# A change to a kernel

A Trainium2 kernel in raw Bass. Each change is traced through the code before it is run; then its result is given, and at the end why.

## The inputs

From the reference program:

~~~python
kernel_name = 'mk_perceiver_d1_seqx_r4_71f5f1'
~~~

The reference program's inputs, by name, type and shape:

~~~text
x: float32 [8, 64, 1024]
ctx_4096: float32 [8, 1024, 1024]
L0_xattn_W_lin1: float32 [128, 512]
L0_xattn_b_lin1: float32 [128]
L0_xattn_W_lin2: float32 [128, 512]
L0_xattn_b_lin2: float32 [128]
L0_xattn_W_conv1: float32 [64, 128]
L0_xattn_W_conv2: float32 [128, 128]
L0_xattn_W_conv3: float32 [64, 256]
L0_attn_scales_q: float32 [8, 4096]
L0_attn_scales_k: float32 [8, 1024]
L0_attn_scales_v: float32 [8, 1024]
L0_attn_scales_o: float32 [32, 1024]
L0_attn_qw_q: int32 [1024, 4096]
L0_attn_qw_k: int32 [1024, 1024]
L0_attn_qw_v: int32 [1024, 1024]
L0_attn_qw_o: int32 [4096, 1024]
L0_ffn_W: float32 [1024, 1024]
L0_ffn_b: float32 [1024]
L0_ffn_A: float32 [1024, 32]
L0_ffn_Bmat: float32 [32, 1024]
L0_ffn_LiMEs: float32 [8, 32]
~~~

## The kernel

This version passes the check below. Parts that the changes do not touch are left out, as marked.

~~~python
from contextlib import ExitStack
import numpy as np
import concourse.bass as bass
from concourse import mybir
ALU = mybir.AluOpType
ACT = mybir.ActivationFunctionType
AX = mybir.AxisListType
F32, F16, BF16, I32 = mybir.dt.float32, mybir.dt.float16, mybir.dt.bfloat16, mybir.dt.int32
NP_BF16 = mybir.dt.np(BF16)
P = 128
B, C, N = 8, 64, 1024
M = 4
# ... lines 13 to 18 stand in the diff
        self.stage, self.sems = 0, []
        self.d_quant = nc.dram_tensor("d_quant", (3 * B, N), I32).ap()
        self.d_key = nc.dram_tensor("d_key", (2, B, M, N), F32).ap()
        self.d_feats = nc.dram_tensor("d_feats", (B, C, N), F32).ap()
        self.d_f = nc.dram_tensor("d_f", (B, C, N), F32).ap()
        self.d_g = nc.dram_tensor("d_g", (B, 8, M, 16, N), F16).ap()
        self.d_x1 = nc.dram_tensor("d_x1", (B * C, N), F32).ap()
class Counted:
    def __init__(self, eng, sem, start=0):
        self.eng, self.sem, self.start, self.n = eng, sem, start, 0
# ... lines 29 to 31 left out
    def then(self, ins):
        self.inc(ins)
        self.eng.wait_ge(self.sem, self.start + self.n)
# ... lines 35 to 37 left out
    def sb(name, shape, dt=F32):
        return ctx.enter_context(nc.sbuf_tensor(name + tag, shape, dt))
    def ps(name, shape, dt=F32):
        return ctx.enter_context(nc.psum_tensor(name + tag, shape, dt))
    def sem(name):
        k.sems.append(nc.alloc_semaphore(name + tag))
        return k.sems[-1]
    return sb, ps, sem
def curve_keys(k):
    nc = k.nc
    with ExitStack() as ctx:
        sb, ps, sem = placing(k, ctx)
# ... lines 50 to 83 left out
        with nc.Block() as block:
# ... lines 85 to 102 left out
            def _(pool):
                pool.iota(point[:, :], pattern=[[1, 64]], base=0, channel_multiplier=64).then_inc(s_point, 1)
                pool.memset(epsc[:, :], EPS).then_inc(s_eps, 1)
            @block.scalar
            def _(act):
                act.wait_ge(s_var, 1)
                act.wait_ge(s_eps, 1)
                act.activation(xstd[:, :], xmv[:, :, 1], ACT.Sqrt, bias=epsc[0:C, :]).then_inc(s_std, 1)
                for h in range(2):
                    act.wait_ge(s_f, 4 * h + 4)
                    act.dma_start(k.d_feats[4 * h:4 * h + 4].rearrange("b c n -> c b n"),
                                  k.F[0:C, 4 * h:4 * h + 4, :]).then_inc(s_fout, 16)
                act.wait_ge(s_fout, 32)
            @block.vector
            def _(v):
# ... lines 118 to 211 left out
                for b in range(B):
                    v.tensor_scalar(k.F[0:C, b, :], xs[:, b, :], xmv[:, b, 0:1], xrstd[:, b:b + 1],
                                    ALU.subtract, ALU.mult).then_inc(s_f, 1)
def curve_ranks(k):
# ... lines 216 to 218 left out
    with ExitStack() as ctx:
        sb, ps, sem = placing(k, ctx)
# ... lines 221 to 233 left out
        with nc.Block() as block:
# ... lines 235 to 249 left out
            def _(pe):
                pe.wait_ge(s_rows, 16)
                for h in range(2):
                    for n in range(NB):
                        last = pe.transpose(psT[:, h, n, :], rows[:, h, n * P:(n + 1) * P], k.id32[0:R, 0:R])
                last.then_inc(s_t, 1)
            @block.vector
            def _(v):
                v.wait_ge(s_t, 1)
                v.tensor_copy(own[:, 0, :, :], psT[:, 0, :, :].rearrange("p n r -> p r n")).then_inc(s_own, 1)
                v.tensor_scalar(own[:, 1, :, :], psT[:, 1, :, :].rearrange("p n r -> p r n"), -1.0, None,
                                ALU.mult).then_inc(s_own, 1)
                v.wait_ge(s_own, 2)
                own0 = own[:, 0, :, :].rearrange("p r n -> p (r n)")
                def step(r, t, i, n, wait):
                    if wait is not None:
                        v.wait_ge(s_sign, wait)
                    v.scalar_tensor_tensor(cmp[:, n % 4, :], wide[:, i, 0, :], own0[:, bass.ds(r * NB + n, 1)],
                                           wide[:, i, 1, :], ALU.subtract, ALU.add).then_inc(s_cmp, 1)
                for i in range(RING):
                    v.wait_ge(s_wide[i], 16)
                    for n in range(NB):
                        at = i * NB + n
# ... lines 273 to 281 left out
            def _(act):
                act.wait_ge(s_own, 2)
                own1 = own[:, 1, :, :].rearrange("p r n -> p (r n)")
                tot = total[:, :, :].rearrange("p r n -> p (r n)")
                with act.Fori(0, R) as r:
                    for n in range(NB):
                        act.wait_ge(s_cmp, r * NB + (n + 1))
                        act.activation(cmp[:, n % 4, :], cmp[:, n % 4, :], ACT.Sign, bias=own1[:, bass.ds(r * NB + n, 1)],
                                       accum_out=tot[:, bass.ds(r * NB + n, 1)]).then_inc(s_sign, 1)
                act.wait_ge(s_sign, R * NB)
                act.copy(cmp[:, 0, 0:1], cmp[:, 0, 0:1]).then_inc(s_tot, 1)
def split_features(k, src, centre, wd, O):
    nc = k.nc
    with ExitStack() as ctx:
        sb, ps, sem = placing(k, ctx)
# ... lines 297 to 301 left out
        s_hi = sem("s_hi")
# ... lines 303 to 312 left out
        with nc.Block() as block:
            @block.scalar
            def _(act):
                for b in range(B):
# ... lines 317 to 320 left out
                    act.copy(hi[:, b % 2, :], src[0:C, b, :]).then_inc(s_hi, 1)
# ... lines 322 to 326 left out
                act.copy(part(B - 1, 0), psC[(B - 1) % 2][:, :].rearrange("p (n o) -> p n o", o=O)).then_inc(s_chi, 1)
            @block.vector
            def _(v):
                def rest(b):
                    v.wait_ge(s_chi, b + 1)
                    v.tensor_tensor(part(b, 1), psC[b % 2][:, :].rearrange("p (n o) -> p n o", o=O), part(b, 0),
                                    ALU.subtract).then_inc(s_clo, 1)
                for b in range(B):
                    v.wait_ge(s_hi, b + 1)
# ... lines 336 to 338 left out
                    v.tensor_tensor(lo[:, b % 2, :], src[0:C, b, :], hi[:, b % 2, :],
                                    ALU.subtract).then_inc(s_lo, 1)
# ... lines 341 to 346 left out
            def _(pool):
                for b in range(B):
                    pool.wait_ge(s_lo, b + 1)
                    if b >= 2:
                        pool.wait_ge(s_dump[b % 2], 16 * (b // 2))
                        pool.wait_ge(s_c, b - 1)
                    pool.tensor_copy(both[:, b % 2, 0, :], hi[:, b % 2, :]).then_inc(s_both, 1)
                    pool.tensor_tensor(both[:, b % 2, 1, :], hi[:, b % 2, :], lo[:, b % 2, :],
                                       ALU.add).then_inc(s_both, 1)
            @block.sync
            def _(sp):
                for b in range(B):
                    sp.wait_ge(s_both, 2 * (b + 1))
                    sp.dma_start(k.d_f[b], both[:, b % 2, 1, :]).then_inc(s_dump[b % 2], 16)
                for u in range(2):
                    sp.wait_ge(s_dump[u], 16 * (B // 2))
# ... lines 363 to 381 left out
def gather(k):
    nc = k.nc
    with ExitStack() as ctx:
        sb, ps, sem = placing(k, ctx)
# ... lines 386 to 393 left out
        with nc.Block() as block:
            @block.vector
            def _(v):
                with v.Fori(0, B) as b:
                    for j in range(M * NB):
                        v.wait_ge(s_freehot, b * (M * NB) + (j + 1))
                        v.tensor_scalar(hot[:, j % 8, :], k.ramp[:, :], rank[:, bass.ds(b * (M * NB) + j, 1)], None,
                                        ALU.is_equal).then_inc(s_hot, 1)
            @block.tensor
            def _(pe):
                pe.sem_inc(s_freehot, 8)
                fT = k.fT[:, :, :, :].rearrange("p b n c -> p (b n c)")
                with pe.Fori(0, B) as b:
                    for m in range(M):
                        pe.wait_ge(s_freeps, b * M + (m + 1))
                        for n in range(NB):
                            pe.wait_ge(s_hot, b * (M * NB) + (m * NB + n + 1))
                            for h in range(2):
                                last = pe.matmul(psG[m % 2][:, 512 * h:512 * h + 512],
                                                 fT[:, bass.ds(b * (NB * P) + n * P, P)],
# ... lines 414 to 417 left out
            def _(act):
                act.sem_inc(s_freeps, 2)
                with act.Fori(0, B) as b:
                    for m in range(M):
                        act.wait_ge(s_freehot, b * (M * NB) + ((m + 1) * NB + 8))
                        act.wait_ge(s_sent[m], b * 16 + 16)
                        act.copy(out[:, m, :], psG[m % 2][:, :]).then_inc(s_freeps, 1)
                        act.wait_ge(s_freeps, b * M + (m + 3))
                        act.dma_start(k.d_g[bass.ds(b, 1), :, m, :, :].rearrange("o q c n -> (o q) c n"),
                                      out[:, m, :]).then_inc(s_sent[m], 16)
                for m in range(M):
                    act.wait_ge(s_sent[m], 16 * B + 16)
            @block.sync
            def _(sp):
                for m in range(M):
                    sp.sem_inc(s_sent[m], 16)
def combine_weights(k, layers):
# ... lines 435 to 441 stand in the diff
            win.append(sb(f"win{i}", [P, 2, P]))
            conv.append(sb(f"conv{i}", [P, O]))
            bias.append(sb(f"bias{i}", [P, 1]))
            psN.append(ps(f"psN{i}", [P, 2, O]))
            psD.append(ps(f"psD{i}", [P, 2 * O + 1]))
        with nc.Block() as block:
            @block.sync
            def _(sp):
                for i, (w_lin, w_win, w_conv, b_lin, _, _, _, _) in enumerate(layers):
                    sp.dma_start(lin[i][:, :], w_lin).then_inc(s_w, 16)
                    sp.dma_start(win[i][:, :, :], w_win.rearrange("c (k r) -> c k r", k=2)).then_inc(s_w, 16)
                    sp.dma_start(conv[i][:, :], w_conv).then_inc(s_w, 16)
                    sp.dma_start(bias[i][:, :], b_lin).then_inc(s_w, 16)
            @block.tensor
            def _(pe):
                pe.wait_ge(s_w, 16 * 4 * len(layers))
                for i, (_, _, _, _, O, _, _, _) in enumerate(layers):
                    for c in range(2):
                        pe.matmul(psN[i][:, c, :], win[i][:, c, :], conv[i][:, :], start=True, stop=True)
                    by_curve = lin[i][:, :].rearrange("c (h r m) -> c h m r", h=2, m=M)
                    for h in range(2):
                        for m in range(M):
                            pe.matmul(psD[i][0:C, h * O:(h + 1) * O], by_curve[:, h, m, :], conv[i][:, :],
                                      start=(m == 0), stop=(m == M - 1))
                    pe.matmul(psD[i][0:O, 2 * O:2 * O + 1], conv[i][:, :], bias[i][:, :], start=True, stop=True
                              ).then_inc(s_comb, 1)
            @block.scalar
# ... lines 469 to 478 stand in the diff
STEP = 64
WIN = 20
AW = 2 * (P + 2 * GP)
SPAN = STEP + 12
PAD = 5
# ... lines 484 to 498 stand in the diff
        mkr = sb("mkr", [3 * GP, 9, G * 4 * WIN], BF16)
        E = sb("E", [ROWS, 2, G * 2, WIN, 2], F32)
        top = sb("top", [ROWS, 2, G * 4], F32)
        tot = sb("tot", [ROWS, 2, G * 4], F32)
# ... lines 503 to 505 left out
        GWs = sb("GWs", [P, 2, 3, O], F32)
        stat = sb("stat", [O, STEPS, 2, 6], F32)
        psS = [ps(f"psS{i}", [P, 512]) for i in range(2)]
        psW = ps("psW", [P, 512])
        psA = ps("psA", [P, 2, 512])
        psY = ps("psY", [P, 2, 512])
        s_w = sem("s_w")
        s_load = [sem("s_load0"), sem("s_load1")]
        s_zero = sem("s_zero")
        s_pool = sem("s_pool")
        s_S = sem("s_S")
        s_sth = sem("s_sth")
        s_dve = sem("s_dve")
        s_sub = sem("s_sub")
        s_exp = sem("s_exp")
        s_A = sem("s_A")
        s_T = sem("s_T")
        s_AT = sem("s_AT")
        s_W = sem("s_W")
# ... lines 525 to 532 stand in the diff
        with nc.Block() as block:
            @block.sync
            def _(sp):
# ... lines 536 to 549 stand in the diff
                            at = flat[bass.ds(b * C + (32 * c + 16 * h), 16), :]
                            sp.dma_start(fr[64 * h:64 * h + 64, u, c, 0:N],
                                         bass.AP(tensor=at.tensor, offset=at.offset, ap=[[0, M], [N, 16], [1, N]])
                                         ).then_inc(s_load[u], 16)
                for u in range(2):
# ... lines 555 to 576 stand in the diff
                            fr[:, par, c, bass.ds(w, G * GP)].unsqueeze(2).to_broadcast([P, G * GP, KNN]),
                            ALU.subtract))
                    if first:
                        pool.wait_ge(s_pool, ch.start + ch.n)
# ... lines 581 to 598 stand in the diff
                        with pool.Fori(1, PER // 2) as q:
                            for u in range(2):
                                stage(b, par, 2 * q + u, u, False)
            @block.tensor
            def _(pe):
# ... lines 604 to 614 stand in the diff
                    pe.matmul(psS[u][0:ROWS, 0:NS], mkl[:, :], mk[:, bass.ds(at, NS)], start=True, stop=False)
                    for g in range(G):
                        for c in range(2):
                            for hl in range(2):
                                last = pe.matmul(psS[u][0:ROWS, 80 * g + 40 * c:80 * g + 40 * c + 40],
                                                 d16[:, u, c, GP * g:GP * g + GP, :],
                                                 sth[:, u, hl, c, GP * g:GP * g + WIN, :],
                                                 start=False, stop=(g == G - 1 and c == 1 and hl == 1))
                    last.then_inc(s_S, 1)
# ... lines 624 to 628 left out
                        last = pe.transpose(psA[:, g // 3, ROWS * (g % 3):ROWS * (g % 3) + ROWS],
                                            A[:, u, g // 2, P * (g % 2):P * (g % 2) + P], k.id32[0:ROWS, 0:ROWS])
                    last.then_inc(s_T, 1)
                def windows(n, u, first):
                    if not first:
# ... lines 634 to 642 stand in the diff
                    pe.wait_ge(s_GW, n + 1)
                    if not first:
                        pe.wait_ge(s_done, 4 * n)
                    for j, (p0, pn) in enumerate(((0, 4 * GP), (4 * GP, STEP - 4 * GP))):
                        for hl in range(2):
                            pe.matmul(psY[0:O, j, 0:pn * KNN], cf[:, bass.ds(n // 2 * (2 * O) + hl * O, O)],
                                      spread[:, u, p0 * KNN:(p0 + pn) * KNN], start=(hl == 0), stop=False)
                    for w in range(3):
                        cols = (2 * GP if w < 2 else STEP - 4 * GP) * KNN
                        at = 2 * ROWS * w if w < 2 else 0
                        last = pe.matmul(psY[0:O, w // 2, at:at + cols], GWs[:, u, w, :],
# ... lines 654 to 673 left out
                turn(STEPS - 2, 0, False)
                windows(STEPS - 1, 1, False)
                sums(STEPS - 2, 0, False)
                turn(STEPS - 1, 1, False)
# ... lines 678 to 691 stand in the diff
                    act.copy(AT[:, u, :].rearrange("p (j n) -> p j n", j=2), psA[:, :, 0:3 * ROWS]).then_inc(s_AT, 1)
                def exps(n, u):
                    act.wait_ge(s_sub, n + 1)
                    act.activation(E[:, u, :, :], E[:, u, :, :], ACT.Exp, scale=0.125).then_inc(s_exp, 1)
# ... lines 696 to 702 stand in the diff
                evacuate(0, 0)
                windows(2, 0)
                turned(0, 0)
                exps(1, 1)
# ... lines 707 to 720 left out
            @block.vector
            def _(v):
                v.memset(A[:, :, :, :], 0.0).then_inc(s_dve, 1)
                v.wait_ge(s_dve, 1)
# ... lines 725 to 731 stand in the diff
                    v.tensor_reduce(m, S, AX.X, ALU.max).then_inc(s_dve, 1)
                    v.wait_ge(s_dve, n * EV + 2)
                    v.tensor_tensor(e, S, m.unsqueeze(3).to_broadcast([ROWS, G * 2, 2, WIN]),
                                    ALU.subtract).then_inc(s_sub, 1)
                def collect(n):
                    v.wait_ge(s_Y, n + 3)
                    for j, (p0, pn) in enumerate(((0, 4 * GP), (4 * GP, STEP - 4 * GP))):
                        v.bn_stats(stat[:, :, j, :].rearrange("o n e -> o n e")[:, bass.ds(n, 1), :],
                                   psY[0:O, j, 0:pn * KNN]).then_inc(s_done, 1)
                        v.tensor_reduce(mh[:, bass.ds(n * STEP + p0, pn)],
                                        psY[0:O, j, 0:pn * KNN].rearrange("o (i a) -> o i a", a=KNN),
                                        AX.X, ALU.max).then_inc(s_done, 1)
                def weights(n, u, first):
                    v.wait_ge(s_exp, n + 1)
                    v.tensor_reduce(tot[:, u, :].rearrange("p (g h) -> p g h", h=2),
                                    E[:, u, :, :, :].rearrange("p g n h -> p g h n"), AX.X, ALU.add).then_inc(s_dve, 1)
# ... lines 748 to 753 left out
                    out = bass.AP(tensor=a.tensor, offset=a.offset,
                                  ap=[list(a.ap[0]), [AW // 2, G], [P // 2, 2], [1, 2 * WIN]])
                    r = inv[:, u, :]
                    r = bass.AP(tensor=r.tensor, offset=r.offset,
                                ap=[list(r.ap[0]), [2, G * 2], [0, WIN], [1, 2]])
                    v.tensor_tensor(out, E[:, u, :, :, :].rearrange("p g n h -> p (g n h)"), r,
                                    ALU.mult).then_inc(s_A, 1)
# ... lines 761 to 775 left out
def instance_norm(k, x, mv, hb, O):
    nc = k.nc
    with ExitStack() as ctx:
        sb, ps, sem = placing(k, ctx)
# ... lines 780 to 787 left out
        with nc.Block() as block:
            @block.scalar
            def _(act):
                act.wait_ge(s_var, 1)
                act.activation(std[0:O, :], var[0:O, :], ACT.Sqrt).then_inc(s_std, 1)
            @block.vector
            def _(v):
                ch = Counted(v, s_chain)
                v.tensor_scalar(var[0:O, :], mv[0:O, :, 1], EPS, None, ALU.add).then_inc(s_var, 1)
# ... lines 797 to 824 left out
    for _ in range(3):
# ... lines 826 to 847 left out
def points_out(k):
    nc = k.nc
    with ExitStack() as ctx:
        sb, ps, sem = placing(k, ctx)
# ... lines 852 to 862 left out
        with nc.Block() as block:
            @block.sync
            def _(sp):
                sp.dma_start(w3[:, :, :], k.given["w_conv3"].rearrange("(h p) o -> p h o", p=P)).then_inc(s_w3, 16)
                sp.dma_start(xin[:, :, :], k.given["x"].rearrange("b c n -> c b n")).then_inc(s_xin, 16)
                sp.wait_ge(s_xin, 16)
            @block.tensor
            def _(pe):
                pe.wait_ge(s_w3, 16)
                for b in range(B):
                    if b >= 2:
                        pe.wait_ge(s_ev, b - 1)
                    for h in range(2):
                        for c, src in enumerate((k.F, k.M2)):
                            last = pe.matmul(psH[b % 2][0:C, h, :], w3[:, c, :], src[:, b, 512 * h:512 * h + 512],
                                             start=(c == 0), stop=(c == 1))
                    last.then_inc(s_h, 1)
            @block.scalar
            def _(act):
                for b in range(B):
                    act.wait_ge(s_h, b + 1)
                    act.copy(x3[:, b, :].rearrange("c (h n) -> c h n", h=2), psH[b % 2][0:C, :, :]).then_inc(s_ev, 1)
            @block.vector
            def _(v):
                for b in range(B):
                    v.wait_ge(s_ev, b + 1)
                    for h in range(2):
                        v.bn_stats(st[:, b, h, :], x3[:, b, 512 * h:512 * h + 512]).then_inc(s_st, 1)
                v.wait_ge(s_st, 2 * B)
                for b in range(B):
                    v.bn_aggr(mv3[:, b, :], st[:, b, :, :])
# ... lines 894 to 896 left out
        with nc.Block() as block:
            @block.vector
            def _(v):
                for b in range(B):
                    v.tensor_tensor(x3[:, b, :], x3[:, b, :], xin[:, b, :], ALU.add).then_inc(s_add, 1)
            @block.sync
            def _(sp):
                for b in range(B):
                    sp.wait_ge(s_add, b + 1)
                    sp.dma_start(k.d_x1[C * b:C * b + C, :], x3[:, b, :]).then_inc(s_x1, 16)
                sp.wait_ge(s_x1, 16 * B)
TOK = B * C
TB = TOK // P
KC = N // P
def token_norm(k, X, xh, xl, load):
    nc = k.nc
    with ExitStack() as ctx:
        sb, ps, sem = placing(k, ctx)
        xn = sb("xn", [P, TB, N])
        st = sb("st", [P, TB, 2, 6])
        mv = sb("mv", [P, TB, 2])
# ... lines 918 to 929 left out
        s_hi = sem("s_hi")
        s_lo = sem("s_lo")
        with nc.Block() as block:
            @block.sync
            def _(sp):
                if load:
                    sp.dma_start(X[:, :, :], k.d_x1.rearrange("(t p) n -> p t n", p=P)).then_inc(s_x, 16)
            @block.vector
            def _(v):
# ... lines 939 to 945 left out
                for b in range(TB):
                    ch.inc(v.bn_aggr(mv[:, b, :], st[:, b, :, :]))
                v.wait_ge(s_chain, ch.n)
                v.tensor_scalar(var[:, :], mv[:, :, 1], EPS, None, ALU.add).then_inc(s_var, 1)
                v.wait_ge(s_std, 1)
                rsqrt(ch, v, r[:, :], t[:, :], std[:, :], var[:, :])
                for b in range(TB):
                    v.tensor_scalar(xn[:, b, :], X[:, b, :], mv[:, b, 0:1], r[:, b:b + 1],
                                    ALU.subtract, ALU.mult).then_inc(s_xn, 1)
                for c in range(KC):
                    v.wait_ge(s_hi, c + 1)
                    v.tensor_tensor(xl[:, c, :], psX[c % 4][:, :, :].rearrange("p t n -> p (t n)"), xh[:, c, :],
                                    ALU.subtract).then_inc(s_lo, 1)
            @block.scalar
            def _(act):
                act.wait_ge(s_var, 1)
                act.activation(std[:, :], var[:, :], ACT.Sqrt).then_inc(s_std, 1)
                for c in range(KC):
                    act.wait_ge(s_T, c + 1)
                    act.copy(xh[:, c, :], psX[c % 4][:, :, :].rearrange("p t n -> p (t n)")).then_inc(s_hi, 1)
            @block.tensor
            def _(pe):
                pe.wait_ge(s_xn, TB)
                for c in range(KC):
                    if c >= 4:
                        pe.wait_ge(s_lo, c - 3)
                    for b in range(TB):
                        last = pe.transpose(psX[c % 4][:, b, :], xn[:, b, c * P:(c + 1) * P], k.id32[:, :])
# ... lines 974 to 980 stand in the diff
            ch.then(v.tensor_copy(dst[p], src[p]))
            ch.then(v.tensor_tensor(src[p], src[p], dst[p], ALU.subtract))
        last = v.tensor_copy(dst[p], src[p])
        if p < 2:
            ch.then(last)
    last.then_inc(done, 1)
def attention(k, xh, xl, ctxh, ctxl):
    nc = k.nc
    with ExitStack() as ctx:
        sb, ps, sem = placing(k, ctx)
# ... lines 991 to 996 left out
        with ExitStack() as scales:
# ... lines 998 to 1001 left out
            s_zero = sem1("s_zero")
            s_sc = sem1("s_sc")
            s_chain = sem1("s_chain")
            with nc.Block() as block:
                @block.sync
                def _(sp):
                    sp.dma_start(k.pick[:, :, :], k.given["c_pick"]).then_inc(s_pick, 16)
                    parts = [k.given["sq"][:, 1024 * i:1024 * i + 1024] for i in range(4)] + [k.given["sk"], k.given["sv"]]
                    for i, src in enumerate(parts):
                        if i:
                            sp.wait_ge(s_sc, i)
                        for p in range(3):
                            sp.dma_start(raw[32 * p:32 * p + KC, :], src).then_inc(s_raw, 16)
                    sp.wait_ge(s_pick, 16)
                @block.gpsimd
                def _(pool):
                    pool.memset(sc[:, :, :], 0.0).then_inc(s_zero, 1)
                @block.vector
                def _(v):
                    v.wait_ge(s_zero, 1)
# ... lines 1022 to 1059 left out
        s_hi = sem("s_hi")
# ... lines 1061 to 1067 left out
        s_S = sem("s_S")
# ... lines 1069 to 1080 left out
        with nc.Block() as block:
            @block.sync
            def _(sp):
                def load(g, half):
                    c = slice(half * (KC // 2), (half + 1) * (KC // 2))
                    sp.dma_start(qw[:, half, :, :], k.given["qw_q"].rearrange("(c p) n -> p c n", p=P)
                                 [:, c, bass.ds(g * QC, QC)]).then_inc(s_wq[half], 16)
                    for i, w in enumerate((k.given["qw_k"], k.given["qw_v"])):
                        sp.dma_start(kvw[:, half, :, HD * i:HD * i + HD], w.rearrange("(c p) n -> p c n", p=P)
                                     [:, c, bass.ds(g * HD, HD)]).then_inc(s_wq[half], 16)
# ... lines 1091 to 1099 left out
            def _(pe):
# ... lines 1101 to 1127 left out
                def scores(g, h, first):
# ... lines 1129 to 1139 left out
                    last.then_inc(s_S, 1)
# ... lines 1141 to 1184 left out
            def _(v):
                def dequant(g, j, first=False):
# ... lines 1187 to 1193 left out
                    v.scalar_tensor_tensor(wt[:, j % 2, 0:w], (qw if o == 0 else kvw)[:, half, c % (KC // 2), :], 8.0,
                                           psB[j % 2][:, 0:w], ALU.subtract, ALU.mult).then_inc(s_deq, 1)
                def rotate(g, n, first):
# ... lines 1197 to 1206 left out
                    v.tensor_tensor(rs[H:P, n % 2, :, :], x[0:H], tb[0:H], ALU.mult).then_inc(s_rope, 1)
                def soften(g, h):
                    v.wait_ge(s_S, 2 * g + (h + 1))
                    v.tensor_reduce(top[:, h, :], psS[:, :, :], AX.X, ALU.max).then_inc(s_soft, 1)
                    v.wait_ge(s_soft, 6 * g + (h + 1))
                    v.tensor_tensor(Pr[:, h, :, :], psS[:, :, :], top[:, h, :].unsqueeze(2).to_broadcast([P, B, C]),
                                    ALU.subtract).then_inc(s_sub, 1)
                def probabilities(g, h):
                    v.wait_ge(s_exp, 2 * g + (h + 1))
                    v.tensor_reduce(tot[:, h, :], Pr[:, h, :, :], AX.X, ALU.add).then_inc(s_soft, 1)
# ... lines 1217 to 1219 left out
                    v.tensor_tensor(Pr[:, h, :, :], Pr[:, h, :, :], inv[:, h, :].unsqueeze(2).to_broadcast([P, B, C]),
                                    ALU.mult).then_inc(s_prob, 1)
# ... lines 1222 to 1255 left out
            def _(act):
                def high(g, u, j):
                    c, o, w = block_of(j)
                    act.wait_ge(s_deq, g * NBLK + (j + 1))
                    act.copy(wh[:, u, c, o:o + w], wt[:, j % 2, 0:w]).then_inc(s_hi, 1)
                def head(g, u, ahead):
# ... lines 1262 to 1267 left out
                    act.mul(vT[:, :], psP[1][:, :], 1 / WSCALE).then_inc(s_vT, 1)
                    some(2)
                    act.wait_ge(s_tr, 3 * g + 1)
                    act.copy(V[:, :, :], psT[:, :, :]).then_inc(s_V, 1)
# ... lines 1272 to 1276 left out
                    for h in range(2):
                        act.wait_ge(s_tr, 3 * g + (h + 2))
                        act.copy(PT[:, h, :, :], psT[:, :, :]).then_inc(s_PT, 1)
# ... lines 1280 to 1294 left out
            def _(pool):
                def low(g, u, j):
                    c, o, w = block_of(j)
                    pool.wait_ge(s_hi, g * NBLK + (j + 1))
                    pool.tensor_tensor(wl[:, u, c, o:o + w], wt[:, j % 2, 0:w], wh[:, u, c, o:o + w],
                                       ALU.subtract).then_inc(s_lo, 1)
                def add(g, n, first):
                    if n == 0 and not first:
                        pool.wait_ge(s_S, 2 * g)
                    pool.wait_ge(s_rope, g * ROT + (n + 1))
                    pool.tensor_tensor(kr[:, :, :] if n == 0 else qr[:, :, n - 1, :], rc[:, n % 2, :, :],
                                       rs[:, n % 2, :, :], ALU.add).then_inc(s_qk, 1)
# ... lines 1307 to 1324 left out
def out_projection(k, X, ctxh, ctxl):
    nc = k.nc
    with ExitStack() as ctx:
        sb, ps, sem = placing(k, ctx)
        OCT, W, HALF = 8, 512, NH
# ... lines 1330 to 1332 left out
        zero = sb("zero", [P, W], F16)
# ... lines 1334 to 1344 left out
        s_hi = sem("s_hi")
# ... lines 1346 to 1348 left out
        s_zero = sem("s_zero")
# ... lines 1350 to 1361 left out
        with nc.Block() as block:
            @block.sync
            def _(sp):
                for p in range(3):
                    sp.dma_start(raw[32 * p:32 * p + NH, :], k.given["so"]).then_inc(s_raw, 16)
                sp.dma_start(X[:, :, :], k.d_x1.rearrange("(t p) n -> p t n", p=P)).then_inc(s_xin, 16)
                wo = k.given["qw_o"].rearrange("(h p) n -> p h n", p=P)
                for o in range(8):
                    if o >= 2:
                        sp.wait_ge(s_deq, OCT * (o - 1))
                    sp.dma_start(ow[:, o % 2, :, :], wo[:, o % 4 * OCT:o % 4 * OCT + OCT, o // 4 * W:o // 4 * W + W]
                                 ).then_inc(s_ow[o % 2], 16)
            @block.tensor
            def _(pe):
                pickf = k.pick[:, :, :].rearrange("r h n -> r (h n)")
                cf = [c[:, :, :].rearrange("p h n -> p (h n)") for c in (ctxh, ctxl)]
                pe.sem_inc(s_mm, AHEAD)
# ... lines 1379 to 1398 left out
                pe.wait_ge(s_zero, 1)
# ... lines 1400 to 1404 left out
            def _(v):
                ch = Counted(v, s_chain)
                v.sem_inc(s_x, 1)
                v.wait_ge(s_zero, 2)
# ... lines 1409 to 1411 left out
                def each(hf, q, i, J):
# ... lines 1413 to 1416 left out
                    v.scalar_tensor_tensor(wt[:, i % AHEAD, :], ow[:, i // OCT, i % OCT, :], 8.0, psB[i % 2][:, :],
                                           ALU.subtract, ALU.mult).then_inc(s_deq, 1)
                def end(hf):
                    v.wait_ge(s_half, hf + 1)
                    for b in range(TB):
                        x = X[:, b, bass.ds(hf * W, W)]
                        v.scalar_tensor_tensor(x, psO[b][:, :], 1 / WSCALE, x, ALU.mult, ALU.add).then_inc(s_x, 1)
# ... lines 1424 to 1426 left out
            def _(act):
                def each(hf, q, i, J):
                    act.wait_ge(s_deq, J + 1)
                    act.wait_ge(s_mm, J + 1)
                    act.copy(wh[:, i % AHEAD, :], wt[:, i % AHEAD, :]).then_inc(s_hi, 1)
                blocks(act, each)
            @block.gpsimd
            def _(pool):
                pool.memset(zero[:, :], 0.0).then_inc(s_zero, 1)
                pool.memset(sc[:, :], 0.0).then_inc(s_zero, 1)
                pool.sem_inc(s_lo, AHEAD)
                def each(hf, q, i, J):
                    pool.wait_ge(s_hi, J + 1)
                    pool.tensor_tensor(wl[:, i % AHEAD, :], wt[:, i % AHEAD, :], wh[:, i % AHEAD, :],
                                       ALU.subtract).then_inc(s_lo, 1)
                blocks(pool, each)
NE, RANK = 8, 32
def feed_forward(k, X, xh, xl):
    nc = k.nc
    with ExitStack() as ctx:
        sb, ps, sem = placing(k, ctx)
# ... lines 1448 to 1463 left out
        one = sb("one", [P, 16])
# ... lines 1465 to 1472 left out
        s_w = [sem("s_w0"), sem("s_w1")]
        s_hi = sem("s_hi")
# ... lines 1475 to 1494 left out
        with nc.Block() as block:
            @block.sync
            def _(sp):
# ... lines 1498 to 1502 left out
                for c in range(KC):
                    if c >= 2:
                        sp.wait_ge(s_lo, c - 1)
                    sp.dma_start(w[:, c % 2, 0:N], k.given["ffn_WT"][c * P:(c + 1) * P, :]).then_inc(s_w[c % 2], 16)
                    sp.dma_start(w[:, c % 2, N:WA], k.given["ffn_A"][c * P:(c + 1) * P, :]).then_inc(s_w[c % 2], 16)
# ... lines 1508 to 1513 left out
            def _(act):
                for c in range(KC):
                    act.wait_ge(s_w[c % 2], 32 * (c // 2 + 1))
                    act.mul(wh[:, c, :], w[:, c % 2, :], WSCALE).then_inc(s_hi, 1)
                act.wait_ge(s_z, 1)
                act.mul(zT[:, :], psZ[:, :], 1 / WSCALE).then_inc(s_zT, 1)
                act.wait_ge(s_need, 1)
                act.activation(e[:, :, :], e[:, :, :], ACT.Exp).then_inc(s_act, 1)
                act.wait_ge(s_need, 2)
                act.activation(g[:, :, :], g[:, :, :], ACT.Sigmoid, scale=2.0).then_inc(s_act, 1)
            @block.gpsimd
            def _(pool):
                pool.wait_ge(s_mx, 1)
                pool.partition_all_reduce(mxa[:, :], mx[:, :], P, bass.bass_isa.ReduceOp.max).then_inc(s_all, 1)
# ... lines 1528 to 1565 left out
            def _(v):
                ch = Counted(v, s_chain)
                for c in range(KC):
                    v.wait_ge(s_hi, c + 1)
                    v.scalar_tensor_tensor(wl[:, c, :], w[:, c % 2, :], WSCALE, wh[:, c, :],
                                           ALU.mult, ALU.subtract).then_inc(s_lo, 1)
                v.wait_ge(s_c, 16 * 5)
                def hidden(i):
                    b, h = tiles[i]
                    v.wait_ge(s_h, i + 1)
                    v.scalar_tensor_tensor(H[:, b, 512 * h:512 * h + 512], psH[i % 4][:, :], 1 / WSCALE,
                                           bias[:, 512 * h:512 * h + 512], ALU.mult, ALU.add).then_inc(s_H, 1)
# ... lines 1578 to 1585 left out
                v.tensor_scalar(mx[:, :], one[:, 0:2], odd[:, :], None, ALU.mult).then_inc(s_mx, 1)
# ... lines 1587 to 1593 left out
                v.tensor_tensor(e[:, :, :], e[:, :, :], one[:, 6:10].unsqueeze(2).to_broadcast([P, TB, NE]),
                                ALU.subtract).then_inc(s_need, 1)
# ... lines 1596 to 1603 left out
                v.tensor_tensor(g[:, :, :], e[:, :, :], best[:, :, 1:2].to_broadcast([P, TB, NE]),
                                ALU.subtract).then_inc(s_need, 1)
# ... lines 1606 to 1610 left out
                v.tensor_tensor(g[:, :, :], g[:, :, :], one[:, 10:14].unsqueeze(2).to_broadcast([P, TB, NE]),
                                ALU.mult).then_inc(s_g, 1)
# ... lines 1613 to 1618 left out
                v.tensor_scalar(zp[:, :], zp[:, :], 0.5, None, ALU.mult).then_inc(s_zp, 1)
# ... lines 1620 to 1626 left out
                for i, (b, h) in enumerate(tiles):
                    v.wait_ge(s_dl, i + 1)
                    x = X[:, b, 512 * h:512 * h + 512]
                    v.tensor_tensor(x, x, psH[i % 4][:, :], ALU.add).then_inc(s_y, 1)
# ... lines 1631 to 1633 left out
        def _(sp):
            pairs = ((k.id32, k.given["c_id32"]), (k.id16, k.given["c_id16"]), (k.ramp, k.given["c_ramp"]))
            for dst, src in pairs:
                sp.dma_start(dst[:, :], src).then_inc(s_const, 16)
            sp.wait_ge(s_const, 16 * len(pairs))
# ... lines 1639 to 1641 left out
        def _(sp):
            sp.dma_start(k.F[C:P, :, :], k.M2[0:C, :, :]).then_inc(s_cf, 16)
            sp.wait_ge(s_cf, 16)
def build(nc, given):
    k = Kernel(nc, given)
    with ExitStack() as ctx:
        sb, ps, sem = placing(k, ctx)
        k.id32 = sb("id32", [P, P])
        k.id16 = sb("id16", [P, P], F16)
        with ExitStack() as first:
            sb, ps, sem = placing(k, first)
            k.ramp = sb("ramp", [P, N], F16)
            k.F = sb("F", [P, B, N])
            k.M2 = sb("M2", [P, B, N])
# ... lines 1656 to 1662 stand in the diff
            combine_weights(k, [(given[f"lin{i + 1}"], given[f"win{i + 1}"], given[f"w_conv{i + 1}"],
                                 given[f"b_lin{i + 1}"], O, wn[i], wd[i], hb[i]) for i, O in enumerate(outputs)])
            curve_keys(k)
            curve_ranks(k)
            for i, (O, src) in enumerate(zip(outputs, (k.F, k.M2))):
                with ExitStack() as layer:
                    sb, ps, sem = placing(k, layer)
                    centre = sb("centre", [P, B * NB, 2, O], F16)
                    with ExitStack() as turned:
                        sb, ps, sem = placing(k, turned)
                        k.fT = sb("fT", [P, B, NB, P], F16)
                        split_features(k, src, centre, wd[i], O)
                        gather(k)
                    edge_layer(k, centre, wn[i], O, k.M2[0:O, :, :], mv)
                instance_norm(k, k.M2, mv, hb[i], O)
# ... lines 1678 to 1682 left out
        with ExitStack() as second:
            sb, ps, sem = placing(k, second)
            xh = sb("xh", [P, KC, TOK], F16)
            xl = sb("xl", [P, KC, TOK], F16)
# ... lines 1687 to 1690 left out
            ctxh = sb("ctxh", [P, NH, TOK], F16)
            ctxl = sb("ctxl", [P, NH, TOK], F16)
# ... lines 1693 to 1742 left out
~~~

## The check

Each version is built for the chip and then run in the instruction-level simulator with its race detector on. The run must end, and the outputs must be finite and agree with the reference within bounds. A version can fail by a data race, a semaphore race, a deadlock, NaN or inf, wrong values, a read of memory that it has not written, or a refusal by the build. The simulator fills memory that was never written with NaN and refuses most reads of bytes that still belong to an earlier tile.

## Change 1, to the kernel above

~~~diff
--- before.py
+++ after.py
@@ -13,6 +13,7 @@
 KNN = 10
 NB = N // P
 EPS = 1e-5
+WSCALE = 256.0
 class Kernel:
     def __init__(self, nc, given):
         self.nc, self.given = nc, given
@@ -435,7 +436,7 @@
     nc = k.nc
     with ExitStack() as ctx:
         sb, ps, sem = placing(k, ctx)
-        s_w, s_comb = sem("s_w"), sem("s_comb")
+        s_w, s_comb, s_hi = sem("s_w"), sem("s_comb"), sem("s_hi")
         lin, win, conv, bias, psN, psD = [], [], [], [], [], []
         for i, (_, _, _, _, O, _, _, _) in enumerate(layers):
             lin.append(sb(f"lin{i}", [P, 2 * C * M]))
@@ -469,10 +470,16 @@
             def _(act):
                 for i, (_, _, _, _, O, wn, wd, hb) in enumerate(layers):
                     act.wait_ge(s_comb, i + 1)
-                    act.copy(wn[:, :, :], psN[i][:, :, :])
+                    act.mul(wn[:, 0, :, :], psN[i][:, :, :], WSCALE).then_inc(s_hi, 1)
                     act.copy(hb[0:O, :], psD[i][0:O, 2 * O:2 * O + 1])
                     act.copy(wd[:, 0, :], psD[i][0:C, 0:O])
                     act.mul(wd[:, 1, :], psD[i][0:C, O:2 * O], -1.0)
+            @block.vector
+            def _(v):
+                for i, (_, _, _, _, O, wn, wd, hb) in enumerate(layers):
+                    v.wait_ge(s_hi, i + 1)
+                    v.scalar_tensor_tensor(wn[:, 1, :, :], psN[i][:, :, :], WSCALE, wn[:, 0, :, :],
+                                           ALU.mult, ALU.subtract)
 G = 6
 GP = 11
 ROWS = GP * KNN
@@ -484,15 +491,15 @@
 GW = N + 16
 STEPS = B * N // STEP
 PER = N // STEP
-def edge_layer(k, centre, Wn, O, maxh, mv):
+def edge_layer(k, centre, wn, O, maxh, mv):
     nc = k.nc
     with ExitStack() as ctx:
         sb, ps, sem = placing(k, ctx)
-        Gp = sb("Gp", [P, 2, 2, 4, GW], F16)
+        Gs = sb("Gs", [P, 2, 2, 2, GW], F16)
+        none = sb("none", [P, 4], F32)
         fr = sb("fr", [P, 2, 2, N + 2], F32)
         sth = sb("sth", [P, 2, 2, 2, SPAN, 2], F16)
-        sts = sb("sts", [P, 2, 2, SPAN, 2], F32)
-        stu = sb("stu", [P, 2, 2, SPAN], F32)
+        stu = sb("stu", [P, 2, SPAN], F32)
         d16 = sb("d16", [P, 2, 2, G * GP, KNN], F16)
         spread = sb("spread", [P, 2, STEP * KNN], F16)
         mkl = sb("mkl", [3 * GP, ROWS], BF16)
@@ -525,8 +532,8 @@
         s_GW = sem("s_GW")
         s_Y = sem("s_Y")
         s_done = sem("s_done")
-        NLOAD = 8 + 4
-        PADS, EDGE, EACH = 2, 5, 4
+        NLOAD = 4 + 4
+        PADS, EDGE, EACH = 1, 5, 3
         BATCH = PADS + EDGE + EACH * PER
         def staged(n):
             return n // PER * BATCH + n % PER * EACH + (PADS + EDGE + EACH)
@@ -536,14 +543,13 @@
                 sp.dma_start(spread[:, :, :], k.given["c_spread"]).then_inc(s_w, 16)
                 sp.dma_start(mkl[:, :], k.given["c_mkl"]).then_inc(s_w, 16)
                 sp.dma_start(mkr[:, :, :], k.given["c_mkr"]).then_inc(s_w, 16)
-                sp.wait_ge(s_zero, 3)
                 def load(b, u):
                     for hl in range(2):
                         for c in range(2):
-                            for h in range(2):
-                                sp.dma_start(Gp[64 * h:64 * h + 64, u, hl, 2 * c + h, PAD:PAD + N],
-                                             k.d_g[bass.ds(b, 1), 4 * hl + 2 * c + h].rearrange("o m c n -> (o m c) n")
-                                             ).then_inc(s_load[u], 16)
+                            at = 4 * hl + 2 * c
+                            sp.dma_start(Gs[:, u, hl, c, PAD:PAD + N],
+                                         k.d_g[bass.ds(b, 1), at:at + 2].rearrange("o h m c n -> (o h m c) n")
+                                         ).then_inc(s_load[u], 16)
                     flat = k.d_f.rearrange("b c n -> (b c) n")
                     for c in range(2):
                         for h in range(2):
@@ -555,22 +561,24 @@
                     load(u, u)
                 with sp.Fori(1, B // 2) as t:
                     for u in range(2):
+                        sp.wait_ge(s_sth, t * (4 * PER) + (u - 1) * (2 * PER))
                         sp.wait_ge(s_pool, t * (2 * BATCH) + (u - 1) * BATCH)
                         load(2 * t + u, u)
             @block.gpsimd
             def _(pool):
-                pool.memset(Gp[:, 0, :, :, :], 0.0).then_inc(s_zero, 1)
-                pool.memset(Gp[:, 1, :, :, :], 0.0).then_inc(s_zero, 1)
-                pool.memset(fr[:, :, :, N:N + 2], 0.0).then_inc(s_zero, 1)
+                pool.memset(Gs[:, :, :, :, 0:PAD], 0.0).then_inc(s_zero, 1)
+                pool.memset(sth[:, :, :, :, :, :], 0.0).then_inc(s_zero, 1)
+                pool.memset(none[:, :], 0.0).then_inc(s_zero, 1)
+                pool.wait_ge(s_zero, 3)
                 def stage(b, par, s, u, first):
                     n = b * PER + s
                     ch = Counted(pool, s_pool, b * BATCH + s * EACH + (PADS if first else PADS + EDGE))
                     w = s * STEP
-                    pool.wait_ge(s_sth, 2 * (n + 1))
-                    ch.then(pool.tensor_tensor(sts[:, u, :, :, :], sth[:, u, 0, :, :, :], sth[:, u, 1, :, :, :], ALU.add))
-                    ch.then(pool.tensor_tensor(stu[:, u, :, :], sts[:, u, :, :, 0], sts[:, u, :, :, 1], ALU.add))
+                    at = bass.ds(w, SPAN)
+                    ch.then(pool.tensor_tensor(stu[:, :, :], Gs[:, par, 0, :, at], Gs[:, par, 1, :, at], ALU.add))
+                    pool.wait_ge(s_S, n + 1)
                     for c in range(2):
-                        g = stu[:, u, c, :]
+                        g = stu[:, c, :]
                         win = bass.AP(tensor=g.tensor, offset=g.offset, ap=[list(g.ap[0]), [1, G * GP], [1, KNN]])
                         ch.inc(pool.tensor_tensor(
                             d16[:, u, c, :, :], win,
@@ -581,18 +589,17 @@
                         for i in range(EDGE):
                             ch.inc(pool.tensor_tensor(
                                 d16[:, u, :, i, 0:PAD - i],
-                                stu[:, u, :, i + 2 * PAD:i + 2 * PAD + 1].to_broadcast([P, 2, PAD - i]),
+                                stu[:, :, i + 2 * PAD:i + 2 * PAD + 1].to_broadcast([P, 2, PAD - i]),
                                 fr[:, par, :, i:i + 1].to_broadcast([P, 2, PAD - i]), ALU.subtract))
                 with pool.Fori(0, B // 2) as t:
                     for par in range(2):
                         b = 2 * t + par
                         pool.wait_ge(s_load[par], t * (16 * NLOAD) + 16 * NLOAD)
-                        for hl in range(2):
-                            last = Gp[:, par, hl, :, PAD + N - 1:PAD + N]
-                            zero = fr[:, par, 0:1, N:N + 1].to_broadcast([P, 4, GW - PAD - N])
-                            pool.tensor_tensor(Gp[:, par, hl, :, PAD + N:GW],
-                                               last.to_broadcast([P, 4, GW - PAD - N]), zero,
-                                               ALU.add).then_inc(s_pool, 1)
+                        edge = Gs[:, par, :, :, :].rearrange("p q c n -> p (q c) n")
+                        pool.tensor_tensor(edge[:, :, PAD + N:GW],
+                                           edge[:, :, PAD + N - 1:PAD + N].to_broadcast([P, 4, GW - PAD - N]),
+                                           none[:, :].unsqueeze(2).to_broadcast([P, 4, GW - PAD - N]),
+                                           ALU.add).then_inc(s_pool, 1)
                         pool.wait_ge(s_pool, b * BATCH + PADS)
                         stage(b, par, 0, 0, True)
                         stage(b, par, 1, 1, False)
@@ -604,11 +611,13 @@
                 pe.wait_ge(s_w, 16 * 3)
                 pe.sem_inc(s_W, 2)
                 pe.sem_inc(s_Y, 2)
+                pe.sem_inc(s_S, 2)
                 mk = mkr[:, :, :].rearrange("k v n -> k (v n)")
                 cf = centre[:, :, :, :].rearrange("p b h o -> p (b h o)")
                 NS = G * 4 * WIN
                 def scores(n, u, first):
                     pe.wait_ge(s_pool, staged(n))
+                    pe.wait_ge(s_sth, 2 * (n + 1))
                     if not first:
                         pe.wait_ge(s_sub, n - 1)
                     at = (n // 2) % (PER // 2) * NS + u * NS
@@ -634,9 +643,10 @@
                         pe.wait_ge(s_GW, n)
                     for w in range(3):
                         for c in range(2):
-                            last = pe.matmul(psW[64 * c:64 * c + 64, O * w:O * w + O],
-                                             sts[:, u, c, 2 * GP * w:2 * GP * w + 32, :],
-                                             Wn[:, c, :], start=True, stop=True, skip_group_check=True)
+                            for q, (x, y) in enumerate(((0, 0), (0, 1), (1, 0))):
+                                last = pe.matmul(psW[64 * c:64 * c + 64, O * w:O * w + O],
+                                                 sth[:, u, x, c, 2 * GP * w:2 * GP * w + 32, :],
+                                                 wn[:, y, c, :], start=(q == 0), stop=(q == 2))
                     last.then_inc(s_W, 1)
                 def sums(n, u, first):
                     pe.wait_ge(s_AT, n + 1)
@@ -678,14 +688,16 @@
                 sums(STEPS - 1, 1, False)
             @block.scalar
             def _(act):
-                Gf = Gp[:, :, :, :, :].rearrange("p b h q n -> p (b h q) n")
+                Gf = Gs[:, :, :, :, :].rearrange("p b q c n -> p (b q c) n")
+                act.wait_ge(s_zero, 3)
                 def windows(n, u):
                     act.wait_ge(s_W, n + 1)
                     act.wait_ge(s_pool, n // PER * BATCH + PADS)
-                    for hl in range(2):
-                        act.copy(sth[:, u, hl, :, :, :].rearrange("p c n h -> p c h n"),
-                                 Gf[:, bass.ds(n // PER % 2 * 8 + 4 * hl, 4), bass.ds(n % PER * STEP, SPAN)]
-                                 .rearrange("p (c h) n -> p c h n", h=2)).then_inc(s_sth, 1)
+                    for h in range(2):
+                        r = slice(64 * h, 64 * h + 64)
+                        act.copy(sth[r, u, :, :, :, h].rearrange("p q c n -> p (q c) n"),
+                                 Gf[r, bass.ds(n // PER % 2 * 4, 4), bass.ds(n % PER * STEP, SPAN)]
+                                 ).then_inc(s_sth, 1)
                 def turned(n, u):
                     act.wait_ge(s_T, n + 1)
                     act.wait_ge(s_Y, n + 1)
@@ -696,7 +708,8 @@
                 def evacuate(n, u):
                     act.wait_ge(s_W, n + 3)
                     act.wait_ge(s_Y, n + 1)
-                    act.copy(GWs[:, u, :, :], psW[:, 0:3 * O].rearrange("p (w o) -> p w o", w=3)).then_inc(s_GW, 1)
+                    act.mul(GWs[:, u, :, :], psW[:, 0:3 * O].rearrange("p (w o) -> p w o", w=3), 1 / WSCALE
+                            ).then_inc(s_GW, 1)
                 windows(0, 0)
                 windows(1, 1)
                 exps(0, 0)
@@ -725,7 +738,7 @@
                 EV = 3
                 mh = maxh.rearrange("o b n -> o (b n)")
                 def soften(n, u):
-                    v.wait_ge(s_S, n + 1)
+                    v.wait_ge(s_S, n + 3)
                     S = psS[u][0:ROWS, 0:G * 4 * WIN].rearrange("p (g n h) -> p g h n", n=WIN, h=2)
                     e = E[:, u, :, :, :].rearrange("p g n h -> p g h n")
                     m = top[:, u, :].rearrange("p (g h) -> p g h", h=2)
@@ -974,7 +987,6 @@
                     last.then_inc(s_T, 1)
 NH, NKV, HD = 32, 8, 128
 REP = NH // NKV
-WSCALE = 256.0
 def split_scales(v, ch, dst, src, done):
     for p in range(3):
         for _ in range(p):
@@ -1656,7 +1668,7 @@
             k.rank = sb("rank", [P, B * M, NB])
             mv = sb("mv", [P, B, 2])
             outputs = (C, 2 * C)
-            wn = [sb(f"wn{i}", [P, 2, O]) for i, O in enumerate(outputs)]
+            wn = [sb(f"wn{i}", [P, 2, 2, O], F16) for i, O in enumerate(outputs)]
             wd = [sb(f"wd{i}", [C, 2, O]) for i, O in enumerate(outputs)]
             hb = [sb(f"hb{i}", [P, 1]) for i in range(2)]
             constants(k)
~~~

### Trace

1. The hunks in order.
   - `WSCALE` moves to the top of the file.
   - `combine_weights` gains `s_hi` and a vector block. `wn` becomes a scaled high part plus a residue, both from `psN[i]`.
   - `edge_layer` swaps `Gp` for `Gs` [P,2,2,2,GW], adds `none`, removes `sts` and makes `stu` single-buffered.
   - `NLOAD` goes 12 to 8, `PADS` 2 to 1, `EACH` 4 to 3.
   - The sync block loses its `s_zero` wait, merges loads and gains an `s_sth` wait.
   - The pool block has new memsets, a new `stu` sum, an `s_S` wait and one edge fill.
   - The tensor block pre-increments `s_S` by 2, waits on `s_sth`, and forms psW from three products.
   - The scalar block writes `sth` by partition halves and scales `GWs`.
   - `soften` waits `n + 3`, and `wn` is allocated as F16 [P,2,2,O].

2. Weights. Act does `act.mul(wn[:, 0, :, :], psN[i]..., WSCALE).then_inc(s_hi, 1)`, and vector waits `s_hi, i + 1` before reading `psN[i]` and `wn[:, 0]`. One PSUM input plus one SBUF input is legal on VectorE, and the output is in SBUF. Does act collide with that read? Its next instructions read `psD[i]`, a separate tensor. Act reading psN0/psD0 while PE fills psN1/psD1 already needs separate banks. The four tensors fit in four banks, so that closes. `WSCALE` is applied once here and undone by `1 / WSCALE` in `evacuate`.

3. Loads. `load` issues 4 DMAs for Gs and 4 for fr, so `NLOAD = 8` and `s_load[u]` gains 128 per batch. The source `at:at + 2` over (h m c) gives 2·4·16 = 128 partitions, with h at 64h, the same placement as before. The destination is columns 5..1028. The memset covers 0..4 and is disjoint, so the lost `s_zero` wait matters to no Gs byte. The edge fill writes 1029..1039.

4. Refill. For t=1, u=0, sp waits `s_sth` for 64 − 32 = 32, which is 2 increments for each of batch 0's 16 steps. It waits `s_pool` for 2·BATCH − BATCH = BATCH, all of batch 0 on pool. For t=3, u=1 the values are 192 and 6·BATCH, covering six batches, 0 to 5. Batch 5 is the last user of slot 1, so the reuse is ordered.

5. Pool counts. BATCH = 1 + 5 + 3·16 = 54. Stage 0 starts at PADS = 1, makes two `stu`/d16 groups (1 + 2) and five edge writes, ending at 9. `staged(0)` = 1+5+3 = 9. For stage 1 the start is 3+6 = 9 and the end 12, and `staged(1)` = 12. For stage 15 the end is 54. The counts agree.

6. `s_S` is pre-incremented by 2. Pool waits n+1, so stage 2 waits for 3, meaning scores(0) finished reading d16[:, 0]. `soften` waits n+3, meaning scores(n) finished. Does anything lock at the start? Stages 0 and 1 pass on the value 2, and `scores` waits on pool and on act's `s_sth`. Act needs only `s_zero` of 3, the initial `s_W` of 2 and `s_pool` of PADS, so no cycle appears.

7. `sth`. Zeroed by pool; act waits `s_zero, 3` before writing. Rows 0..63 get h=0 and rows 64..127 get h=1, leaving the other halves zero. PE waits `s_sth, 2 * (n + 1)`, so both halves are present. The last slice is 44+32 = 76 = SPAN, and in Gs 960+76 = 1036 ≤ 1040. Everything is inside written columns.

8. psW. Each (w, c) region opens with q=0 and closes with q=2 before the next opens. The Trainium skill's PSUM page says `first_mm` clears bits, not data, over bank and quadrants, so completed neighbours keep their values and no open group is cut. The products hi·hi, hi·lo, lo·hi reproduce the window times weight.

9. `stu` with one buffer: stage n+1 overwrites it after stage n's two d16 subtractions read it, with no wait between. Is this unsafe across cores? Every operation is over the same 128 partitions, and the Trainium skill's GPSIMD page gives each core its own 16 partitions and makes the hazard one across different cores. Each core finishes its own share first, so the overwrite follows the read. How strictly the detector treats this pair is not shown, so some doubt remains here.

10. The removed memsets, one by one. The two over `Gp` are replaced by load, pad and edge fill. The third was `pool.memset(fr[:, :, :, N:N + 2], 0.0)`. The new third is `pool.memset(none[:, :], 0.0)`, which feeds the edge fill in place of fr's zero column. Does anything still read fr past N?

11. `fr` is still [P, 2, 2, N + 2]. Its DMAs write `fr[64 * h:64 * h + 64, u, c, 0:N]`, columns 0..1023. The d16 subtraction still reads `fr[:, par, c, bass.ds(w, G * GP)]`, with width 6·11 = 66. Stage 0 reads 0..65. Stage 7 has w=448 and reads 448..513. Stage 15 has w=960 and reads 960..1025. Columns 1024 and 1025 lie inside the tensor, but the deleted memset was their only writer, and the diff adds none.

12. Could that read be masked? It happens in the pool instruction itself, for both c in batch 0, so the values land in d16 columns 64 and 65. PE then takes `GP * g` for g=5, columns 55..65, as stationary data. If the bytes are NaN, the score rows of those two padding points are NaN, and subtract, exp and A follow. Ignoring the points in the final 20-point window comes only later. If an earlier phase's tensor occupied the address, the bytes are stale data of that tensor, which the simulator refuses.

13. Weighing. Counts, refills and the PSUM groups close. The `stu` reuse is at most a possible complaint. The unwritten read at s=15 of batch 0 is certain on every schedule, since no ordering supplies those two columns. The forecast is a refusal for reading memory the kernel has not written in `fr`; a NaN report would be the same fault seen later.

Verdict before the run: it reads memory that it has not written, or goes out of bounds (chance of passing: 6 in 100).

### Result

The version failed with a data race.

~~~text
RaceCondition: Single-core race (core 0)
WRITE(Gs_10) without proper synchronization with prior op WRITE(Gs_10) which is Pool instruction #24, but this WRITE is only synchronized with Pool instructions through #23. The current op is SDMA packets on HWDGE queue of SP (qSPDynamicHW) engines 0,1,2,3,4,5,6,7,8,9,10,11,12,13,14,15 (#98 on engine 0).
The two writes touch different bytes of one aligned 4-byte SBUF block, which the hardware read-modify-writes as a unit.
Prior Instruction I-2541 :  PL Memset out=[dt.float16@Gs_10_set:[[8320, 128], [1040, 8], [1, 5]]] mode=Const constant=0  update:S[s_zero_10]++1
Current Instruction I-2404 :  SP DMACopy out=[dt.float16@Gs_10_set+5:[[8320, 128], [1, 1024]]] in=[dt.float16@d_g_set:[[1024, 128], [1, 1024]]] queue=qSPDynamicHW mode=Copy oob_is_err=True cce_op=AluOpType.bypass single_packet=False ant_dge_precooked=True  update:S[s_load0_10]+=16
~~~

## Trying a fix

`I-2541` is the Pool memset of `Gs[:, :, :, :, 0:PAD]`, F16 columns 0 to 4. `I-2404` is `load`'s DMA starting at column 5. Column 4 holds bytes 8 and 9, column 5 bytes 10 and 11: one aligned block, bytes 8 to 11. Step 3 took disjoint columns as enough. The change deleted `sp.wait_ge(s_zero, 3)`, so nothing orders the DMA after memset #24. The SP queue must wait again before its first loads; Pool's edge fill and the refills already wait on `s_load` and `s_pool`. A second lost initialization, from steps 11 and 12, is mended too: the batch-end subtraction reads `fr` columns 1024 and 1025, whose memset was dropped. Restoring it makes four memsets, so every printed `s_zero` wait in `edge_layer` becomes 4.

~~~diff
--- before.py
+++ after.py
@@ -544,4 +544,5 @@
                 sp.dma_start(mkl[:, :], k.given["c_mkl"]).then_inc(s_w, 16)
                 sp.dma_start(mkr[:, :, :], k.given["c_mkr"]).then_inc(s_w, 16)
+                sp.wait_ge(s_zero, 4)
                 def load(b, u):
                     for hl in range(2):
@@ -570,5 +571,6 @@
                 pool.memset(sth[:, :, :, :, :, :], 0.0).then_inc(s_zero, 1)
                 pool.memset(none[:, :], 0.0).then_inc(s_zero, 1)
-                pool.wait_ge(s_zero, 3)
+                pool.memset(fr[:, :, :, N:N + 2], 0.0).then_inc(s_zero, 1)
+                pool.wait_ge(s_zero, 4)
                 def stage(b, par, s, u, first):
                     n = b * PER + s
@@ -690,5 +692,5 @@
             def _(act):
                 Gf = Gs[:, :, :, :, :].rearrange("p b q c n -> p (b q c) n")
-                act.wait_ge(s_zero, 3)
+                act.wait_ge(s_zero, 4)
                 def windows(n, u):
                     act.wait_ge(s_W, n + 1)
~~~

All four memsets precede any Pool wait, so the SP wait cannot deadlock, and every load follows the padding write. The restored `fr` columns are F32 and share no 4-byte block with the loads. Three waits agree on the new count of 4. The remaining risk is the single `stu`: its overwrite after the preceding d16 reads has only Pool order, and the detector has not yet reached it. Passing is the likelier outcome. Chance of passing: 77 in 100.

The patched version failed with a data race.

~~~text
RaceCondition: Single-core race (core 0)
WRITE(stu_10) without proper synchronization with prior op READ(stu_10) which is Pool instruction #32, but this WRITE is only synchronized with Pool instructions through #31.
Prior Instruction I-2579 :  PL TensorTensor wait:S[s_pool_10]>=R[Pool_tmp_2576] out=[dt.float16@d16_10_set:[[2640, 128], [660, 2], [1, 5]]] in=[dt.float32@stu_10_set+10:[[152, 128], [76, 2], [0, 5]], dt.float32@fr_10_set:[[4104, 128], [1026, 2], [0, 5]]] op=AluOpType.subtract  update:S[s_pool_10]++1
Current Instruction I-2584 :  PL TensorTensor out=[dt.float32@stu_10_set:[[152, 128], [1, 152]]] in=[dt.float16@Gs_10_set+64:[[8320, 128], [1040, 2], [1, 76]], dt.float16@Gs_10_set+2144:[[8320, 128], [1040, 2], [1, 76]]] op=AluOpType.add  update:S[s_pool_10]++1
~~~

### A second try, on top of the first

The first fault is gone; one it hid now shows, the doubt of step 9. Counting Pool instructions from memset #24: memsets #24 to #27, edge fill #28, `stu` sum #29, two subtractions #30 and #31, then five edge writes from #32. `I-2579`, the `i = 0` edge write, reads `stu` at offset 10. `I-2584` is stage 1's sum (`Gs` offset 64), overwriting `stu` after only the wait through #31. Removing the `u` dimension of `stu` set this off; program order alone does not satisfy the detector. Each sum must wait for every earlier Pool step, including plain stages' two subtractions. `ch.start` is that count: 1 for stage 0, then 3 + 1 + 5 = 9 for stage 1, 12 for stage 2. Waiting there keeps one buffer.

~~~diff
--- before.py
+++ after.py
@@ -578,4 +578,5 @@
                     w = s * STEP
                     at = bass.ds(w, SPAN)
+                    pool.wait_ge(s_pool, ch.start)
                     ch.then(pool.tensor_tensor(stu[:, :, :], Gs[:, par, 0, :, at], Gs[:, par, 1, :, at], ALU.add))
                     pool.wait_ge(s_S, n + 1)
~~~

Each `stu` overwrite now follows completion of all its earlier Pool readers, in both the first and the repeated stages. The wait counts only increments already issued by the same Pool stream, so it cannot deadlock, and no count changes. It also orders `d16` reuse against older Pool writes. Remaining risks are a later race in code the detector has not reached, or the values from the split weights; both look modest. Chance of passing: 84 in 100.

The patched version passed the check.

The run confirms that waits before the first loads and before each `stu` sum satisfy the check; no chip ran it. The patch supplies both orders, keeping one `stu` buffer but giving up the overlap of a sum with its predecessor's last Pool steps. "Each sum must wait for every earlier Pool step" is too strong: the earlier readers of `stu` suffice, and restoring its `u` dimension would also leave a wait between a read and the overwrite. Removing that dimension did not set the race off alone: the wait on the dropped `sts` sum would still have covered the earlier readers. The `fr` memset was never tested alone.

## Why change 1 failed

The deciding rule comes from the first message: the hardware read-modify-writes an aligned 4-byte SBUF block as a unit, so an engine's write and a DMA's write of different bytes in one block need an order. Before the change, `sp.wait_ge(s_zero, 3)` protected these lines: it put the full memsets of `Gp` before every load.

The second rule is the detector's: a Pool write over bytes that an earlier Pool instruction reads needs a wait that covers that reader's completion, or an explicit drain. Before the change `stu` had one buffer per `u`, and each stage filled `sts` and waited for it before it wrote `stu`, so more than one wait lay between a read and the reuse of its buffer.

By the first message's rule, a chip could lose column 5 or a pad zero in an overlap (not run). The Trainium skill's SBUF page reports that DMAs write exactly the intended bytes at element-aligned addresses, so the harm in an overlap rests on the message.

The trace in hindsight. Step 3 went wrong: "The memset covers 0..4 and is disjoint, so the lost `s_zero` wait matters to no Gs byte." It compared element columns and assumed that separate bytes cannot conflict. `PAD = 5`, the F16 of `Gs` and the deleted wait were all printed.

Step 9 saw that the `stu` overwrite has no wait and argued from cores: all operands cover the same 128 partitions, so one core serves both the read and the overwrite of a partition. By the page that step 9 cites, a core starts an instruction only after its share of the one before, so the wait on `ch.start` answers the detector and not a fault shown for a chip. The argument does not satisfy the detector, and the first patched run reported this reuse with an edge write of stage 0 as the reader. Step 9 named only the two subtractions, which in stage 0 the wait before the edge writes already covers. Step 13 had called it "at most a possible complaint". The patched version waits for `ch.start` and passes.

Steps 10 to 13 found the unwritten `fr` columns 1024 and 1025, and their arithmetic holds. The patched version restores the memset. The read lies in stage 15 of batch 0, after the first loads and after the first reuse of `stu`, so step 13 ranked it ahead of two faults met earlier. Its own failure was not run.

To carry over. When no wait orders an engine's write and a DMA's write of neighbouring bytes, such as a pad fill and a load, convert the boundary to bytes and check that it falls on a multiple of four; in a tensor that starts on such a multiple, with rows of whole 4-byte blocks, a boundary at an odd F16 column puts both writers in one block. When a buffer loses a copy, or a step with a wait is dropped, look for the wait that covers the buffer's last readers.
